# A change to a kernel

A Trainium2 kernel in Tile. Each change is traced through the code before it is run; then its result is given, and at the end why.

## The inputs

From the reference program:

~~~python
kernel_name = 'mk_adj_resnorm_d2_adj_512_2eb7de'
def setup_inputs(seed: int = 0):
    np.random.seed(seed)
    _w = jnp.asarray
    def _rec_inputs():
        import jax
        import jax.numpy as jnp
        _gk = jax.random.key(seed)
        x = -0.000929 + 1 * jax.random.normal(jax.random.fold_in(_gk, 1), (32, 512, 512), jnp.float32)
        _a = jax.random.bernoulli(jax.random.fold_in(_gk, 2), 0.03125, (512, 512))
        adj = _a.astype(jnp.int32)
        return x, adj
    x, adj = _rec_inputs()
    def _L0_gnn_setup():
        import jax, jax.numpy as jnp
        import numpy as np
        B, K, DIN, DOUT = (32, 64, 512, 512)
        key = jax.random.key(seed)
        k1, k2, k3, k4 = jax.random.split(key, 4)
        x = jax.random.normal(k1, (B, K, DIN), dtype=jnp.float32)
        adj = jax.random.randint(k2, (K, K), 0, 2, dtype=jnp.int32)
        W = jax.random.normal(k3, (DOUT, 2 * DIN), dtype=jnp.float32) * 0.02
        b = jax.random.normal(k4, (DOUT,), dtype=jnp.float32) * 0.02
        return {'x': x, 'adj': adj, 'W': W, 'b': b}
    _L0_gnn_all = _L0_gnn_setup()
    _L0_gnn_in = {k: v for k, v in _L0_gnn_all.items() if k in ('W', 'b', )}
    del _L0_gnn_all
    def _L1_gnn_setup():
        import jax, jax.numpy as jnp
        import numpy as np
        D_MODEL = 512
        NUM_HEADS = 8
        D_HEAD = D_MODEL // NUM_HEADS
        B, N = (4, 2048)
        key = jax.random.key(seed)
        ks = jax.random.split(key, 10)
        s = 1.0 / np.sqrt(D_MODEL)
        inp = {'h': jax.random.normal(ks[0], (B, N, D_MODEL), dtype=jnp.float32), 'adj': jax.random.randint(ks[1], (N, N), 0, 2, dtype=jnp.int32), 'Wq': jax.random.uniform(ks[2], (D_MODEL, D_MODEL), jnp.float32, -s, s), 'bq': jax.random.uniform(ks[3], (D_MODEL,), jnp.float32, -s, s), 'Wk': jax.random.uniform(ks[4], (D_MODEL, D_MODEL), jnp.float32, -s, s), 'bk': jax.random.uniform(ks[5], (D_MODEL,), jnp.float32, -s, s), 'Wv': jax.random.uniform(ks[6], (D_MODEL, D_MODEL), jnp.float32, -s, s), 'bv': jax.random.uniform(ks[7], (D_MODEL,), jnp.float32, -s, s), 'Wo': jax.random.uniform(ks[8], (D_MODEL, D_MODEL), jnp.float32, -s, s), 'bo': jax.random.uniform(ks[9], (D_MODEL,), jnp.float32, -s, s)}
        return inp
    _L1_gnn_all = _L1_gnn_setup()
    _L1_gnn_in = {k: v for k, v in _L1_gnn_all.items() if k in ('Wq', 'bq', 'Wk', 'bk', 'Wv', 'bv', 'Wo', 'bo', )}
    del _L1_gnn_all
    return {
        "x": x,
        "adj": adj,
        "L0_gnn_W": _L0_gnn_in["W"],
        "L0_gnn_b": _L0_gnn_in["b"],
        "L1_gnn_Wq": _L1_gnn_in["Wq"],
        "L1_gnn_bq": _L1_gnn_in["bq"],
        "L1_gnn_Wk": _L1_gnn_in["Wk"],
        "L1_gnn_bk": _L1_gnn_in["bk"],
        "L1_gnn_Wv": _L1_gnn_in["Wv"],
        "L1_gnn_bv": _L1_gnn_in["bv"],
        "L1_gnn_Wo": _L1_gnn_in["Wo"],
        "L1_gnn_bo": _L1_gnn_in["bo"],
    }
~~~

## The kernel

This version passes the check below.

~~~python
from contextlib import ExitStack
from types import SimpleNamespace
import concourse.bass as bass
import concourse.tile as tile
from concourse import mybir
from concourse.masks import make_identity
from concourse._compat import with_exitstack
FT = mybir.dt.float32
FR = mybir.dt.float32r
BF = mybir.dt.bfloat16
I32 = mybir.dt.int32
AF = mybir.ActivationFunctionType
OP = mybir.AluOpType
AX = mybir.AxisListType
P = 128
H = 8
EPS = 1e-5
BIG = 1e30
SAFE = 1e18
@with_exitstack
def gnn_attention_kernel(
    ctx: ExitStack,
    tc: tile.TileContext,
    x: bass.AP,
    adj: bass.AP,
    wiT: bass.AP,
    wjT: bass.AP,
    b0: bass.AP,
    wqT: bass.AP,
    bq: bass.AP,
    wkT: bass.AP,
    bk: bass.AP,
    wvT: bass.AP,
    bv: bass.AP,
    woT: bass.AP,
    bo: bass.AP,
    out: bass.AP,
):
    nc = tc.nc
    B, N, D = x.shape
    NC = N // P
    DC = D // P
    HP = H // 2
    HD = D // H
    Q = N // 2
    QSCALE = HD ** -0.5
    assert N == 512 and D == 512 and HD == 64
    const = ctx.enter_context(tc.tile_pool(name="const", bufs=1))
    psum = ctx.enter_context(tc.tile_pool(name="psum", bufs=2, space=bass.MemoryType.PSUM))
    dram = ctx.enter_context(tc.tile_pool(name="dram", bufs=1, space=bass.MemoryType.DRAM))
    ctx.enter_context(tc.manual_schedule())
    fast = ctx.enter_context(ExitStack())
    pools = SimpleNamespace(work=fast.enter_context(tc.tile_pool(name="work", bufs=2)))
    def work(shape, name, bufs, dtype=FT):
        return pools.work.tile(shape, dtype, name=name, bufs=bufs)
    def big():
        return work([P, 4, N], "big", 6)
    def mm_tile(bank):
        return psum.tile([P, 512], FT, name="mm" + bank, bufs=1)
    def ov_tile():
        return psum.tile([P, 512], FT, name="ov", bufs=2)
    def sc_tile():
        return psum.tile([P, 2, N], FT, name="sc", bufs=2)
    def turn_tile():
        return sc_tile()[:, 0, :]
    HA, HR = {}, {}
    XT, XA, XD, AX_T, HT, MV = {}, {}, {}, {}, {}, {}
    QT, KT, V, OT = {}, {}, {}, {}
    TX, TA, TH, TO = {}, {}, {}, {}
    def rows(ap):
        return ap.rearrange("(c p) d -> p c d", p=P)
    def load_xa(b, q):
        if q == 0:
            XA[b] = work([P, DC, N], "xa", 1)
        src = x[b].rearrange("(t p) (c q f) -> q p c t f", p=32, q=4, f=32)
        nc.sync.dma_start(XA[b][32 * q:32 * q + 32].rearrange("p c (t f) -> p c t f", f=32), src[q])
    def load_x(b):
        XT[b] = work([P, NC, D], "xh", 3)
        nc.sync.dma_start(XT[b], rows(x[b]))
    def load_row(name, src):
        t = const.tile([P, D], FT, name=name)
        nc.gpsimd.dma_start(t, bass.AP(tensor=src.tensor, offset=src.offset, ap=[[0, P], [1, D]]))
        return t
    def load_col(name, src):
        t = const.tile([P, DC], FT, name=name)
        nc.gpsimd.dma_start(t, src)
        return t
    def load_w(t, src, eng):
        eng.dma_start(t, rows(src))
        return t
    adj_i = work([P, NC, N], "big", 6, I32)
    for ic in range(NC):
        nc.sync.dma_start(adj_i[:, ic, :], adj[ic * P:(ic + 1) * P, :])
    load_x(0)
    W = {}
    def load_halves(name, src, tag, eng):
        W[name] = [work([P, 2, D], tag, 3) for _ in range(2)]
        for j in range(2):
            eng.dma_start(W[name][j], rows(src)[:, 2 * j:2 * j + 2, :])
    ident = const.tile([P, P], FT, name="ident")
    make_identity(nc, ident)
    ones = const.tile([P, P], FT, name="ones")
    nc.gpsimd.memset(ones, 1.0)
    mhalf = const.tile([P, 1], FT, name="mhalf")
    nc.gpsimd.memset(mhalf, -0.5)
    load_halves("wi", wiT, "k", nc.sync)
    load_halves("wj", wjT, "oT", nc.sync)
    for name, src in (("wv", wvT), ("wq", wqT)):
        t = load_w(work([P, NC, D], "v", 2), src, nc.sync)
        W[name] = [t[:, 0:2, :], t[:, 2:4, :]]
    load_halves("wk", wkT, "q", nc.sync)
    load_x(1)
    def load_wo():
        t = work([P, NC, D], "xh", 3)
        for h in range(4):
            for g in range(2):
                nc.sync.dma_start(t[32 * h:32 * h + 32, 2 * g:2 * g + 2], woT.rearrange("(g h r d) o -> g h d r o", g=2, h=4, r=2)[g, h])
        return t
    wo = load_wo()
    W["wo"] = [wo[:, 0:2, :], wo[:, 2:4, :]]
    adj_f = big()
    for ic in range(NC):
        nc.vector.tensor_copy(adj_f[:, ic, :], adj_i[:, ic, :])
    def turned(adj_f, t, also=None):
        for jc in range(NC):
            pt = turn_tile()
            for ic in range(NC):
                nc.tensor.transpose(pt[:, ic * P:(ic + 1) * P], adj_f[:, ic, jc * P:(jc + 1) * P], ident)
            nc.scalar.copy(t[:, jc, :], pt)
            if also is not None:
                nc.vector.tensor_copy(also[:, jc, :], pt)
        return t
    told = const.tile([P, B * 4 + 1], FT, name="told")
    adjR = const.tile([P, NC, N], FR, name="adjR")
    adjT = turned(adj_f, big(), adjR)
    deg_r = const.tile([P, N], FT, name="deg_r")
    onesR = work([P, P], "rl", 1, FR)
    nc.scalar.copy(onesR, ones)
    pd = mm_tile("a")
    for jc in range(NC):
        nc.tensor.matmul(pd, onesR, adjR[:, jc, :], start=(jc == 0), stop=(jc == NC - 1))
    deg_c = const.tile([P, NC], FT, name="deg_c")
    SPLIT = {}
    def split(b, dc):
        xs = XT[b][:, :, dc * P:(dc + 1) * P]
        hi = work([P, NC, P], "xhi", 2, FR)
        lo = work([P, NC, P], "xlo", 2, FR)
        nc.scalar.copy(hi, xs)
        nc.gpsimd.tensor_sub(lo, xs, hi.bitcast(FT))
        SPLIT[b, dc] = (hi, lo)
    def ahead(b):
        split(b, 0)
        split(b, 1)
    ahead(0)
    nc.scalar.copy(deg_r, pd)
    b0_r = load_row("b0_r", b0)
    bo_r = load_row("bo_r", bo)
    bq_c = load_col("bq_c", bq)
    bk_c = load_col("bk_c", bk)
    bv_c = const.tile([P, DC], FT, name="bv_c")
    for h in range(4):
        for g in range(2):
            nc.sync.dma_start(bv_c[32 * h:32 * h + 32, 2 * g:2 * g + 2], bv.rearrange("(g h r d) -> g h d r", g=2, h=4, r=2)[g, h])
    edge = const.tile([P, NC, N], BF, name="edge")
    def graph_forms(part):
        if part == 3:
            nc.vector.reduce_sum(deg_c, adj_f, axis=AX.X)
        elif part == 0:
            nc.vector.tensor_tensor(adj_f, adjT, adjR.bitcast(FT), op=OP.not_equal)
        elif part == 1:
            nc.vector.reduce_sum(told[:, B * 4:], adj_f.rearrange("p c i -> p (c i)"), axis=AX.X)
            nc.vector.tensor_scalar(told[:, B * 4:], told[:, B * 4:], 2.0 * SAFE, None, op0=OP.mult)
        else:
            nc.vector.tensor_scalar(edge, adjT, 0.0, None, op0=OP.not_equal)
    RING = 7
    WS = {}
    def ring_tile():
        return work([P, 2, Q], "ring", RING)
    def room(name, part):
        if name == "wq" and part == 0:
            t = work([P, DC, N], "xa", 1)
            return [t[:, 0:2, :], t[:, 2:4, :]]
        if (name, part) in (("wq", 1), ("wi", 1)):
            return [work([P, 2, N], "es", 2)]
        return [work([P, 2, N], "oT" if name == "wo" else "e", 3 if name == "wo" else 4) for _ in range(2 - part)]
    def combine(name, eng, part):
        w = W[name]
        a11, a12, a21, a22 = [w[j][:, :, Q * i:Q * i + Q] for i in range(2) for j in range(2)]
        t = room(name, part)
        t = [u[:, c].rearrange("p (c i) -> p c i", c=2) for u in t for c in range(2)]
        if part == 0:
            s1, s2, s4 = t[:3]
            eng.tensor_tensor(s1, a21, a22, op=OP.add)
            eng.tensor_tensor(s2, s1, a11, op=OP.subtract)
            eng.tensor_tensor(s4, a12, s2, op=OP.subtract)
            made = ((6, s2), (5, s1), (3, s4))
            if name == "wo":
                made += ((1, a11), (2, a12))
        else:
            s3, n22 = t[:2]
            eng.tensor_tensor(s3, a11, a21, op=OP.subtract)
            eng.tensor_scalar(n22, a22, -1.0, 1.0, op0=OP.mult, op1=OP.mult)
            made = ((7, s3), (4, n22))
        for i, u in made:
            WS[name, i] = dram.tile([P, 2, Q], FT, name=f"{name}_{i}")
            nc.sync.dma_start(WS[name, i], u)
    for name, src in (("wi", wiT), ("wj", wjT), ("wv", wvT), ("wq", wqT), ("wk", wkT)):
        WS[name, 1] = rows(src)[:, 0:2, 0:Q]
        WS[name, 2] = rows(src)[:, 2:4, 0:Q]
    KEYS, TILES = [], []
    ring = SimpleNamespace(used=0)
    def prefetch():
        while len(TILES) < min(len(KEYS), ring.used + RING) and KEYS[len(TILES)] in WS:
            t = ring_tile()
            nc.sync.dma_start(t, WS[KEYS[len(TILES)]])
            TILES.append(t)
    def take(key):
        t = TILES[ring.used]
        assert KEYS[ring.used] == key
        ring.used += 1
        return t
    def ln_stats(mv, y):
        st = work([P, 6], "st", 4)
        nc.vector.bn_stats(st, y)
        nc.vector.bn_aggr(mv[:, 0:2], st)
        nc.gpsimd.tensor_scalar(mv[:, 2:3], mv[:, 1:2], EPS, 1.0, op0=OP.add, op1=OP.mult)
        nc.gpsimd.tensor_tensor(mv[:, 3:4], mv[:, 2:3], mhalf, OP.pow)
        nc.gpsimd.tensor_scalar(mv[:, 4:5], mv[:, 0:1], mv[:, 3:4], -1.0, op0=OP.mult, op1=OP.mult)
    def ln_apply(mv, y):
        nc.scalar.activation(y, y, AF.Identity, bias=mv[:, 4:5], scale=mv[:, 3:4])
    def stats(b, half):
        for ic in range(2 * half, 2 * half + 2):
            MV[b, ic] = work([P, 5], "mv", 12)
            ln_stats(MV[b, ic], XT[b][:, ic, :])
    def apply(b, half):
        for ic in range(2 * half, 2 * half + 2):
            ln_apply(MV.pop((b, ic)), XT[b][:, ic, :])
    def l0_gather(b, dc, bank, adjT=None):
        xt = XT[b]
        if dc == 0:
            if b not in XA:
                XD[b] = big()
            AX_T[b] = big()
        if b not in XA:
            pt = turn_tile()
            for jc in range(NC):
                nc.tensor.transpose(pt[:, jc * P:(jc + 1) * P], xt[:, jc, dc * P:(dc + 1) * P], ident)
            nc.vector.tensor_mul(XD[b][:, dc, :], pt, deg_r)
        pm = mm_tile(bank)
        if adjT is None:
            parts = SPLIT.pop((b, dc))
            for w in range(2):
                for jc in range(NC):
                    nc.tensor.matmul(pm, parts[w][:, jc, :], adjR[:, jc, :],
                                     start=(w == 0 and jc == 0), stop=(w == 1 and jc == NC - 1))
        else:
            for jc in range(NC):
                nc.tensor.matmul(pm, xt[:, jc, dc * P:(dc + 1) * P], adjT[:, jc, :],
                                 start=(jc == 0), stop=(jc == NC - 1))
        nc.scalar.copy(AX_T[b][:, dc, :], pm)
        if adjT is None and dc + 2 < DC:
            split(b, dc + 2)
    def l0_turn(b, dc):
        if dc == 0:
            XD[b] = big()
        nc.vector.transpose(XD[b][:, dc, :], XA[b][:, dc, :])
        nc.gpsimd.tensor_tensor(XD[b][:, dc, :], XD[b][:, dc, :], deg_r, op=OP.mult)
    def base(b, ics):
        for ic in ics:
            y = XT[b][:, ic, :]
            nc.vector.scalar_tensor_tensor(y, b0_r, deg_c[:, ic:ic + 1], y, op0=OP.mult, op1=OP.add)
    def l0_norm(b, ic):
        y = XT[b][:, ic, :]
        if ic == 0:
            HT[b] = big()
        pt = turn_tile()
        for dc in range(DC):
            nc.tensor.transpose(pt[:, dc * P:(dc + 1) * P], y[:, dc * P:(dc + 1) * P], ident)
        nc.scalar.copy(HT[b][:, :, ic * P:(ic + 1) * P], pt.rearrange("p (c i) -> p c i", c=DC))
    def h_store(b, half):
        if half == 0:
            HR[b] = dram.tile([N, D], FT, name="hd", bufs=2)
        nc.scalar.dma_start(rows(HR[b])[:, 2 * half:2 * half + 2, :], XT[b][:, 2 * half:2 * half + 2, :])
    def h_load(b, half):
        if half == 0:
            HA[b] = work([P, DC, N], "xa", 1).rearrange("p (n c) (d i) -> p n (c d) i", n=2, d=2)
        src = HR[b].rearrange("(t p) (c q f) -> q p c t f", p=32, q=4, f=32)
        for q in range(4):
            nc.sync.dma_start(HA[b][32 * q:32 * q + 32, half].rearrange("p c (t f) -> p c t f", f=32),
                              src[q][:, :, 8 * half:8 * half + 8, :])
    def h_turn(b, half):
        if half == 0:
            HT[b] = big()
        nc.vector.transpose(HT[b][:, :, Q * half:Q * half + Q], HA[b][:, half])
    def add_bo(b, half):
        for ic in range(2 * half, 2 * half + 2):
            y = XT[b][:, ic, :]
            nc.gpsimd.tensor_add(y, y, bo_r)
    def quarter(src, j, n):
        return src[:, 2 * j:2 * j + 2, Q * n:Q * n + Q]
    def ot_quarter(b):
        return lambda j, n: OT[b, j][:, :, Q * n:Q * n + Q]
    def combos(T, b, quarters, which, part=None):
        if b not in T:
            T[b] = big().rearrange("p t (c i) -> p t c i", c=2)
        c = slice(0, Q) if part is None else slice(part * P, part * P + P)
        t1, t2, t3, t4 = [T[b][:, i, :, c] for i in range(4)]
        b11, b12, b21, b22 = [quarters(j, n)[:, :, c] for j in range(2) for n in range(2)]
        for i in which:
            dst, p, q = {1: (t1, b12, b11), 2: (t2, b22, t1), 3: (t3, b22, b12), 4: (t4, t2, b21)}[i]
            nc.gpsimd.tensor_tensor(dst, p, q, op=OP.subtract)
    GROUP = {1: "X", 2: "X", 6: "Y", 7: "Y", 4: "Y", 5: "Z", 3: "Z"}
    OPEN = {}
    NAMES = {"l0": ("wi", "wj"), "pj": ("wo",), "v": ("wv",), "q": ("wq",), "k": ("wk",)}
    def sources(kind, b):
        if kind == "l0":
            return [(lambda j, n: quarter(XD[b], j, n), TX[b] if b in TX else None),
                    (lambda j, n: quarter(AX_T[b], j, n), TA[b] if b in TA else None)]
        if kind == "pj":
            return [(ot_quarter(b), TO[b] if b in TO else None)]
        return [(lambda j, n: quarter(HT[b], j, n), TH[b] if b in TH else None)]
    def piece(kind, b, i, bank):
        g = GROUP[i]
        first = (kind, b, g) not in OPEN
        if first:
            OPEN[kind, b, g] = mm_tile(bank)
        pm = OPEN[kind, b, g]
        terms = []
        for name, (quarters, T) in zip(NAMES[kind], sources(kind, b)):
            a = {1: (0, 0), 2: (1, 0), 3: (1, 1)}.get(i)
            terms.append((take((name, i)), quarters(*a) if a else T[:, {5: 0, 6: 1, 7: 2, 4: 3}[i]]))
        for c in range(2):
            for n, (w, t) in enumerate(terms):
                for kc in range(2):
                    cut = slice(c * P, (c + 1) * P)
                    lhs, rhs = (w[:, kc, cut], t[:, kc, :]) if kind in "qk" else (t[:, kc, cut], w[:, kc, :])
                    nc.tensor.matmul(pm[:, c * Q:(c + 1) * Q], lhs, rhs, start=first,
                                     stop=(kc == 1 and n == len(terms) - 1), skip_group_check=True)
                    first = False
        prefetch()
        pm = pm.rearrange("p (c i) -> p c i", c=2)
        if i == 1:
            p1 = OPEN[kind, b, "p1"] = work([P, 2, Q], "p1", 3)
            nc.scalar.copy(p1, pm)
        p1 = OPEN[kind, b, "p1"]
        f, n = {1: (0, 0), 2: (0, 0), 6: (0, 1), 3: (0, 1), 4: (1, 0), 7: (1, 1), 5: (1, 1)}[i]
        if kind in ("l0", "pj"):
            y = XT[b]
            if i == 1:
                for n, f in ((1, 0), (1, 1), (0, 1)):
                    d = quarter(y, n, f)
                    nc.gpsimd.tensor_tensor(d, d, p1, op=OP.add)
            else:
                d = quarter(y, n, f)
                nc.vector.tensor_tensor(d, d, pm, op=OP.add)
        else:
            new = (kind, b, f, n) not in OPEN
            OPEN[kind, b, f, n] = True
            if kind == "v":
                if i == 1:
                    V[b] = work([P, NC, D], "v", 2)
                d = quarter(V[b], n, f)
                if i == 2:
                    nc.scalar.copy(d, pm)
                elif i != 1:
                    nc.vector.tensor_tensor(d, pm, p1 if new else d, op=OP.add)
                return
            T, bias = (QT, bq_c) if kind == "q" else (KT, bk_c)
            if i == 1:
                return
            if (b, f) not in T:
                T[b, f] = work([P, 2, N], kind, 3)
            d = T[b, f][:, :, Q * n:Q * n + Q]
            if i != 2 and not new:
                nc.vector.tensor_tensor(d, pm, d, op=OP.add)
                return
            for c in range(2):
                bc = bias[:, 2 * f + c:2 * f + c + 1]
                if i == 2:
                    nc.scalar.activation(d[:, c], pm[:, c, :], AF.Identity, bias=bc, scale=1.0)
                else:
                    nc.vector.scalar_tensor_tensor(d[:, c], pm[:, c, :], bc, p1[:, c, :], op0=OP.add, op1=OP.add)
    SC, E, ES, PV, RL = {}, {}, {}, {}, {}
    def scores(b, hp, kc):
        ps = sc_tile()
        for s in range(2):
            r = slice(s * HD, (s + 1) * HD)
            nc.tensor.matmul(ps[:, s, :], KT[b, hp // 2][r, hp % 2, kc * P:(kc + 1) * P],
                             QT[b, hp // 2][r, hp % 2, :], start=True, stop=True)
        SC[hp] = ps
        nc.scalar.activation(ps, ps, AF.Exp, scale=QSCALE)
    def mask(hp, kc):
        ps = SC.pop(hp)
        e = E[hp % 2, kc] = work([P, 2, N], "e", 4)
        nc.vector.tensor_tensor(e, ps, edge[:, kc:kc + 1, :].to_broadcast([P, 2, N]), op=OP.mult)
    def presum(i, kc):
        if kc == 1:
            ES[i] = work([P, 2, N], "es", 2)
            nc.gpsimd.tensor_add(ES[i], E[i, 0], E[i, 1])
        else:
            nc.vector.tensor_add(ES[i], ES[i], E[i, kc])
    def values(b, g, kc):
        if kc == 0:
            PV[g] = [ov_tile(), ov_tile()]
        for r in range(2):
            for h in range(4):
                c0 = (4 * g + h) * HD + 32 * r
                nc.tensor.matmul(PV[g][r][32 * h:32 * h + 32, :], V[b][:, kc, c0:c0 + 32], E[h // 2, kc][:, h % 2, :],
                                 start=(kc == 0), stop=(kc == NC - 1))
    def sums(g, kcs=(1,), last=1):
        if g not in RL:
            RL[g] = (sc_tile()[:, 0, :], work([P, N], "rl", 1))
        for kc in kcs:
            for h in range(4):
                src = ES[h // 2] if kc == 1 else E[h // 2, kc]
                nc.tensor.matmul(RL[g][0][32 * h:32 * h + 32, :], ones[:, :32], src[:, h % 2, :], start=(kc == 1), stop=(kc == last))
    def drain(b, g):
        j = 2 * (b * 2 + g)
        nc.scalar.activation(RL[g][1], RL[g][0], AF.Identity, accum_out=told[:, j:j + 1])
    def invert(g, part):
        c = slice(part * P, (part + 1) * P)
        nc.vector.reciprocal(RL[g][1][:, c], RL[g][1][:, c])
    def tell(b, g):
        j = 2 * (b * 2 + g) + 1
        nc.vector.reduce_sum(told[:, j:j + 1], RL.pop(g)[1], axis=AX.X)
    def scale(b, g, r, c=slice(0, N)):
        if (b, g) not in OT:
            OT[b, g] = work([P, 2, N], "oT", 3)
        nc.vector.tensor_mul(OT[b, g][:, r, c], PV[g][r][:, c], RL[g][1][:, c])
    def rest(b, g):
        return [(invert, g, c) for c in range(4)] + [(scale, b, g, 0), (scale, b, g, 1), (tell, b, g)]
    def store(b):
        nc.sync.dma_start(rows(out[b]), XT.pop(b))
    STEPS = 2 * HP
    PC, TR, GA = 1.73, 0.44, 1.9
    FLUSH = (0.0, None)
    def z(f, *a):
        return (0.0, f, *a)
    def pc(kind, b, i, bank):
        return (2 * PC if kind == "l0" else PC, piece, kind, b, i, bank)
    ORDER = (1, 2, 6, 7, 4, 5, 3)
    LATE = (5, 3, 6, 7, 4)
    def banks(n):
        return ("a", "b") if n % 2 == 0 else ("b", "a")
    def phase_a(n):
        A, K = banks(n)
        if n == B:
            return [pc("k", n - 1, i, bank) for i, bank in ((5, A), (6, K), (3, A))]
        xq, aq = lambda j, m: quarter(XD[n], j, m), lambda j, m: quarter(AX_T[n], j, m)
        g = [(GA, l0_gather, n, dc, A) for dc in range(DC)]
        k = [pc("k", n - 1, i, K) for i in LATE]
        res = []
        for i in range(DC):
            res += g[i:i + 1] + k[i:i + 1] + [z(l0_turn, n, i)]
            res += [z(base, n, ((), (0,), (1,), (2, 3))[i])]
            if i == 1:
                res += [z(combos, TX, n, xq, (1,)), z(combos, TA, n, aq, (1,))]
        return res + [z(combos, TX, n, xq, (2,)), z(combos, TA, n, aq, (2,)),
                      z(combos, TX, n, xq, (3, 4)), z(combos, TA, n, aq, (3, 4)),
                      pc("l0", n, 1, A), k[4]]
    def first():
        g = [(TR + GA, l0_gather, 0, dc, "b") for dc in range(DC)]
        half = lambda name, i: z(combine, name, nc.gpsimd if name in ("wi", "wj") else nc.vector, i)
        y = [(8 * PC / 4, plain, ic) for ic in range(NC)]
        n = [(TR, l0_norm, 0, ic) for ic in range(NC)]
        return [g[0], z(graph_forms, 3), g[1], g[2], half("wv", 0), g[3], z(base, 0, range(2)), z(base, 0, range(2, 4)), half("wv", 1),
                y[0], z(scaled, 0), half("wq", 0), half("wi", 0), y[1], z(scaled, 1), half("wq", 1), half("wi", 1), z(fold, 0), y[2], half("wk", 0), half("wj", 0),
                z(scaled, 2), n[0], y[3], half("wk", 1), half("wj", 1), n[1], (2 * PC, fold, 1), z(scaled, 3)]
    def plain(ic):
        pm = mm_tile("ab"[ic % 2])
        c = slice(ic * P, (ic + 1) * P)
        for j, (t, w) in enumerate(((XD[0], W["wi"]), (AX_T[0], W["wj"]))):
            for dc in range(DC):
                nc.tensor.matmul(pm, t[:, dc, c], w[dc // 2][:, dc % 2, :], start=(j + dc == 0), stop=(j == 1 and dc == DC - 1))
        y = XT[0][:, ic, :]
        nc.vector.tensor_add(y, y, pm)
        MV[0, ic] = work([P, 5], "mv", 12)
        ln_stats(MV[0, ic], y)
    def scaled(ic):
        ln_apply(MV.pop((0, ic)), XT[0][:, ic, :])
    def project(m, i):
        res = [pc("pj", m, i, banks(m)[1])]
        if i == 1:
            res = [z(combos, TO, m, ot_quarter(m), (1,))] + res
        if i == 2:
            res = [FLUSH] + res + [z(combos, TO, m, ot_quarter(m), (2, 3, 4))]
        return res
    def phase_b(n):
        m = n - 2
        if m < 0:
            res = []
            side = [z(add_bo, 0, i) for i in range(2)]
            A, K = banks(n)
            for i, bank in ((2, A), (6, K), (5, A), (7, K), (4, K), (3, A)):
                res.append(pc("l0", n, i, bank))
                if i == 4:
                    res += [z(stats, n, 0)]
                if i in (2, 6):
                    res += [z(combine, "wo", nc.vector, int(i == 6))]
                res += side[:1]
                side = side[1:]
            return res + [z(apply, n, 0), z(stats, n, 1), (TR, l0_norm, n, 0), (TR, l0_norm, n, 1)]
        A = banks(n)[0]
        l0 = {i: pc("l0", n, i, A) for i in ORDER}
        return [l0[2], *project(m, 1), l0[6], *project(m, 2), l0[7], z(add_bo, n - 1, 0), *project(m, 6), l0[4], z(stats, n, 0),
                *project(m, 7), z(between, apply, n, 0), z(between, h_store, n, 0), z(h_load, n, 0), l0[5], z(add_bo, n - 1, 1), *project(m, 4),
                z(h_turn, n, 0), l0[3], z(stats, n, 1), *project(m, 5)]
    def phase_c(n):
        m = n - 2
        norm = [(TR, l0_norm, n, ic) for ic in range(NC)]
        h = lambda j, i: quarter(HT[n], j, i)
        A, K = banks(n)
        v, q, k = [{i: pc(kind, n, i, bank) for i in ORDER} for kind, bank in (("v", A), ("q", K), ("k", A))]
        if m < 0:
            res = [v[1]] + ([z(apply, n, 1)] if n else []) + [q[1], v[2], norm[2], norm[3], z(combos, TH, n, h, (1, 2)), k[1],
                                                             z(combos, TH, n, h, (3, 4)), q[2], k[2]]
        else:
            res = [v[1], *project(m, 3), z(apply, n, 1), z(h_store, n, 1), z(stats, m, 0), v[2], z(stats, m, 1),
                   q[1], z(h_load, n, 1), k[1], z(apply, m, 0), q[2], z(between, h_turn, n, 1), z(apply, m, 1), z(store, m),
                   z(combos, TH, n, h, (1, 2)), z(combos, TH, n, h, (3, 4)), k[2]]
        side = []
        if n == 0:
            side = [z(graph_forms, 2), None, z(graph_forms, 0), None, z(graph_forms, 1)]
        for i in LATE:
            for f in q[i], v[i]:
                res += [f] + [g for g in side[:1] if g]
                side = side[1:]
                if i in (6, 7) and n < B - 1:
                    res += [z(load_xa, n + 1, 2 * (i == 7) + (f is v[i]))]
            if i == 3 and 0 < n < B - 1:
                res += [z(load_x, n + 1)]
            if i == 7 and n + 1 < B:
                res += [z(ahead, n + 1)]
        return res
    def fold(part):
        if part == 0:
            bv_w = OPEN["fold"] = work([P, DC, P], "rl", 1)
            for dc in range(DC):
                nc.vector.tensor_scalar(bv_w[:, dc, :], ones, bv_c[:, dc:dc + 1], None, op0=OP.mult)
        else:
            pd = ov_tile()
            for dc in range(DC):
                nc.tensor.matmul(pd, OPEN["fold"][:, dc, :], W["wo"][dc // 2][:, dc % 2, :], start=(dc == 0), stop=(dc == DC - 1))
            nc.vector.tensor_add(bo_r, bo_r, pd)
    def by_steps(todo, half=None):
        total, done, at, res = sum(f[0] for f in todo), 0.0, 0, []
        half = total / 2 if half is None else half
        for step in range(STEPS):
            res.append([])
            upto = half * (step + 1) / 4 if step < 4 else half + (total - half) * (step - 3) / 4
            while at < len(todo) and (done < upto - 1e-6 or step == STEPS - 1):
                res[-1].append(todo[at])
                done += todo[at][0]
                at += 1
        return res
    def last_steps():
        m = B - 2
        A, K = banks(B)
        p = {i: pc("pj", m, i, K if i in (6, 7, 4) else A) for i in ORDER}
        c = [z(combos, TO, m, ot_quarter(m), (1, 2)), z(combos, TO, m, ot_quarter(m), (3, 4))]
        own = [(4 * GA, last_part, c, 0) for c in range(2)]
        k = [pc("k", B - 1, i, K) for i in (7, 4)]
        return [[z(last_load), k[0], FLUSH, c[0], p[1], c[1], k[1]], [p[2], p[6]], [p[5], p[7], z(add_bo, B - 1, 0), z(add_bo, B - 1, 1)],
                [p[3]], [p[4]], [own[0], z(stats, m, 0), z(stats, m, 1)], [own[1], z(apply, m, 0), z(apply, m, 1), z(store, m)], []]
    def run(f):
        f[1](*f[2:])
    def between(f, *a):
        f(*a)
    ACC = {}
    def last_load():
        t = load_wo()
        W["wo"] = [t[:, 0:2, :], t[:, 2:4, :]]
    def last_part(c, half=None, ic=None):
        if c == 0:
            if half == 0:
                ACC[0], ACC[1] = mm_tile("a"), mm_tile("b")
            else:
                ACC[ic] = sc_tile()[:, 0, :]
        for ic in (range(2 * half, 2 * half + 2) if ic is None else (ic,)):
            if c == 0:
                nc.tensor.matmul(ACC[ic], ident, XT[B - 1][:, ic, :], start=True, stop=False)
            nc.tensor.matmul(ACC[ic], OT[B - 1, c // 2][:, c % 2, ic * P:(ic + 1) * P], W["wo"][c // 2][:, c % 2, :],
                             start=False, stop=(c == 3))
    def last_rows(ic):
        y = XT[B - 1][:, ic, :]
        mv = work([P, 5], "mv", 12)
        ln_stats(mv, ACC[ic])
        nc.scalar.activation(y, ACC[ic], AF.Identity, bias=mv[:, 4:5], scale=mv[:, 3:4])
        nc.sync.dma_start(rows(out[B - 1])[:, ic, :], y)
    def flags():
        nc.vector.reduce_sum(tot, told, axis=AX.X)
        pd = ov_tile()
        nc.tensor.matmul(pd[:, 0:1], ones, tot, start=True, stop=True)
        nc.vector.tensor_scalar(tot, pd[:, 0:1], SAFE, None, op0=OP.is_lt)
        nc.vector.tensor_scalar(again, tot, -1.0, 1.0, op0=OP.mult, op1=OP.add)
    PERIODS = [first() + phase_c(0) + phase_a(1)]
    half = None
    for n in range(1, B):
        todo = phase_b(n) + phase_c(n) + phase_a(n + 1)
        if n < B - 1:
            half = sum(f[0] for f in todo) / 2
        PERIODS += [by_steps(todo, half)]
    PERIODS += [last_steps()]
    for f in PERIODS[0] + [f for p in PERIODS[1:] for todo in p for f in todo]:
        if f[1] is piece:
            KEYS.extend((name, f[4]) for name in NAMES[f[2]])
    tot = const.tile([P, 1], FT, name="tot")
    again = const.tile([P, 1], I32, name="again")
    for f in PERIODS[0]:
        run(f)
        if f[1] is combine:
            prefetch()
    due = []
    for n in range(1, B + 1):
        b = n - 1
        alone = b == B - 1
        size = 1 if alone else 2
        for step in range(0, STEPS, size):
            g, kc = divmod(step, NC)
            extra = []
            for i in range(2):
                scores(b, 2 * g + i, kc)
            for f in due:
                values(*f)
            for i in range(2):
                mask(2 * g + i, kc)
            todo = [f for todo in PERIODS[n][step:step + size] for f in todo]
            while todo and todo[0][1] is between:
                run(todo.pop(0))
            if due and due[-1][2] == NC - 1:
                pb, pg = due[-1][:2]
                sums(pg, *(((1, 3), 3) if pb == B - 1 else ()))
                drain(pb, pg)
                extra = rest(pb, pg)
            due = [(b, g, kc + i) for i in range(size)]
            late = [(presum, i, c) for _, _, c in due if c > 0 for i in range(2)]
            if alone:
                if kc > 2 - g:
                    late = []
            else:
                for i in range(2):
                    scores(b, 2 * g + i, kc + 1)
                for f in late if kc > 0 else []:
                    if f[2] == kc:
                        f[0](*f[1:])
                late = [(mask, 2 * g + i, kc + 1) for i in range(2)] + extra[-1:] + [f for f in late if f[2] > kc]
                for f in extra[:-1] if extra else late[:1]:
                    f[0](*f[1:])
                late, extra = late[0 if extra else 1:], []
            for f in todo:
                if f is FLUSH:
                    some = len(extra)
                else:
                    if f[1] is l0_norm:
                        for g in late:
                            g[0](*g[1:])
                        late = []
                    run(f)
                    some = 0 if f[0] == 0.0 else len(extra) if step == 0 and alone else max(1, round(f[0] / PC))
                    if f[1] is piece and f[2] == "l0" and f[4] == 3:
                        some = 0
                if some:
                    for g in late[:1] + extra[:some]:
                        g[0](*g[1:])
                    late, extra = late[1:], extra[some:]
            for g in late + extra:
                g[0](*g[1:])
    sums(1, (1, 2), 3)
    values(B - 1, 1, 3)
    sums(1, (3,), 3)
    drain(B - 1, 1)
    for ic in range(NC):
        c = slice(ic * P, (ic + 1) * P)
        invert(1, ic)
        scale(B - 1, 1, 0, c)
        scale(B - 1, 1, 1, c)
        if ic < 2:
            last_part(0, 1, ic + 2)
            last_part(1, 1, ic + 2)
        last_part(2, ic=ic)
        last_part(3, ic=ic)
        if ic > 0:
            last_rows(ic - 1)
    tell(B - 1, 1)
    last_rows(NC - 1)
    flags()
    fast.close()
    flag = nc.values_load(again[0:1, 0:1], min_val=0, max_val=1)
    with tc.If(flag > 0), tc.tile_pool(name="general", bufs=1) as pools.work:
        wi, wj, wv, wq, wk, wo = [load_w(work([P, DC, D], f"w{i}", 1), src, nc.sync)
                                  for i, src in enumerate((wiT, wjT, wvT, wqT, wkT, woT))]
        adj_i = work([P, NC, N], "big", 6, I32)
        nc.sync.dma_start(adj_i, rows(adj))
        adj_f = big()
        nc.vector.tensor_copy(adj_f, adj_i)
        adj_t = turned(adj_f, work([P, NC, N], "adj_t", 1))
        pd = mm_tile("a")
        for jc in range(NC):
            nc.tensor.matmul(pd, ones, adj_t[:, jc, :], start=(jc == 0), stop=(jc == NC - 1))
        nc.scalar.copy(deg_r, pd)
        bias_m = work([P, NC, N], "bias_m", 1)
        nc.vector.tensor_scalar(bias_m, adj_i, 0.0, -BIG, op0=OP.is_equal, op1=OP.mult)
        any_c = work([P, NC], "any_c", 1)
        nan_c = work([P, NC], "nan_c", 1)
        nc.vector.reduce_max(any_c, bias_m, axis=AX.X)
        nc.vector.tensor_scalar(any_c, any_c, 0.0, None, op0=OP.is_equal)
        nc.vector.reciprocal(nan_c, any_c)
        nc.vector.tensor_scalar(nan_c, nan_c, 0.0, None, op0=OP.mult)
        bq_s = work([P, DC], "bq_s", 1)
        nc.vector.tensor_scalar(bq_s, bq_c, QSCALE, None, op0=OP.mult)
        def product(terms):
            pm = mm_tile("a")
            for i, (lhs, rhs) in enumerate(terms):
                nc.tensor.matmul(pm, lhs, rhs, start=(i == 0), stop=(i == len(terms) - 1))
            return pm
        with tc.For_i(0, B, 1) as b:
            g = "general"
            xt = XT[g] = work([P, NC, D], "xh", 1)
            nc.sync.dma_start(xt, x[bass.ds(b, 1)].rearrange("o (c p) d -> p (o c) d", p=P))
            for dc in range(DC):
                l0_gather(g, dc, "b", adj_t)
            base(g, range(2))
            base(g, range(2, 4))
            for ic in range(NC):
                c = slice(ic * P, (ic + 1) * P)
                pm = product([(src[:, dc, c], w[:, dc, :]) for src, w in ((XD[g], wi), (AX_T[g], wj)) for dc in range(DC)])
                nc.vector.tensor_add(xt[:, ic, :], xt[:, ic, :], pm)
            for half in range(2):
                stats(g, half)
                apply(g, half)
            for ic in range(NC):
                l0_norm(g, ic)
            for half in range(2):
                add_bo(g, half)
            V[g] = work([P, NC, D], "v", 1)
            for ic in range(NC):
                c = slice(ic * P, (ic + 1) * P)
                nc.vector.tensor_copy(V[g][:, ic, :], product([(HT[g][:, dc, c], wv[:, dc, :]) for dc in range(DC)]))
            for hp in range(HP):
                c = slice(hp * P, (hp + 1) * P)
                qt, kt = work([P, N], "q", 1), work([P, N], "k", 1)
                for t, w, bias, by in ((qt, wq, bq_s, QSCALE), (kt, wk, bk_c, 1.0)):
                    pm = product([(w[:, dc, c], HT[g][:, dc, :]) for dc in range(DC)])
                    nc.scalar.activation(t, pm, AF.Identity, bias=bias[:, hp:hp + 1], scale=by)
                OT[g, hp] = work([P, N], "oT", HP)
                for qb in range(NC):
                    ps = sc_tile()
                    pr = work([P, 2, N], "pr", 1)
                    sm = work([P, 8], "sm", 1)
                    pT = work([P, 2, NC, P], "pT", 1)
                    for s in range(2):
                        r = slice(s * HD, (s + 1) * HD)
                        nc.tensor.matmul(ps[:, s, :], qt[r, qb * P:(qb + 1) * P], kt[r, :], start=True, stop=True)
                    for s in range(2):
                        nc.vector.tensor_tensor_reduce(pr[:, s, :], ps[:, s, :], bias_m[:, qb, :], 1.0, -3.0e38,
                                                       OP.add, OP.max, sm[:, s:s + 1])
                    nc.vector.tensor_scalar(sm[:, 2:4], sm[:, 0:2], -1.0, nan_c[:, qb:qb + 1],
                                            op0=OP.mult, op1=OP.add)
                    for s in range(2):
                        nc.scalar.activation(pr[:, s, :], pr[:, s, :], AF.Exp, bias=sm[:, 2 + s:3 + s], scale=1.0,
                                             accum_out=sm[:, 4 + s:5 + s])
                    nc.vector.reciprocal(sm[:, 6:8], sm[:, 4:6])
                    for s in range(2):
                        nc.vector.tensor_scalar(pr[:, s, :], pr[:, s, :], sm[:, 6 + s:7 + s], None, op0=OP.mult)
                        pt = mm_tile("b")
                        for kc in range(NC):
                            nc.tensor.transpose(pt[:, kc * P:(kc + 1) * P], pr[:, s, kc * P:(kc + 1) * P], ident)
                        nc.vector.tensor_copy(pT[:, s].rearrange("p c i -> p (c i)"), pt)
                    pm = ov_tile()
                    for kc in range(NC):
                        for s in range(2):
                            c0 = hp * P + s * HD
                            nc.tensor.matmul(pm[s * HD:(s + 1) * HD, :P], V[g][:, kc, c0:c0 + HD], pT[:, s, kc, :],
                                             start=(kc == 0), stop=(kc == NC - 1))
                    nc.scalar.copy(OT[g, hp][:, qb * P:(qb + 1) * P], pm[:, :P])
            for ic in range(NC):
                c = slice(ic * P, (ic + 1) * P)
                pm = product([(OT[g, hp][:, c], wo[:, hp, :]) for hp in range(HP)])
                nc.vector.tensor_add(xt[:, ic, :], xt[:, ic, :], pm)
            for half in range(2):
                stats(g, half)
                apply(g, half)
            nc.sync.dma_start(out[bass.ds(b, 1)].rearrange("o (c p) d -> p (o c) d", p=P), XT.pop(g))
def kernel(**inputs):
    import numpy as _np
    import concourse.bacc as _bacc
    import concourse.tile as _tile
    from concourse import mybir as _mybir
    from concourse.bass_utils import run_bass_kernel_spmd as _run
    a = {k: _np.asarray(v) for k, v in inputs.items()}
    D = a["x"].shape[-1]
    W = a["L0_gnn_W"]
    laid = {
        "x": a["x"],
        "adj": a["adj"],
        "wiT": W[:, :D].T,
        "wjT": W[:, D:].T,
        "b0": a["L0_gnn_b"],
        "wqT": a["L1_gnn_Wq"].T,
        "bq": a["L1_gnn_bq"].reshape(-1, 128).T,
        "wkT": a["L1_gnn_Wk"].T,
        "bk": a["L1_gnn_bk"].reshape(-1, 128).T,
        "wvT": a["L1_gnn_Wv"].T,
        "bv": a["L1_gnn_bv"],
        "woT": a["L1_gnn_Wo"].T,
        "bo": a["L1_gnn_bo"],
    }
    nc = _bacc.Bacc("TRN2", target_bir_lowering=False, num_devices=1)
    arrays, args = {}, []
    for name, v in laid.items():
        v = _np.ascontiguousarray(v)
        arrays[f"in_{name}_dram"] = v
        args.append(nc.dram_tensor(f"in_{name}_dram", v.shape, _mybir.dt.from_np(v.dtype), kind="ExternalInput").ap())
    args.append(nc.dram_tensor("out_0_dram", a["x"].shape, _mybir.dt.float32, kind="ExternalOutput").ap())
    with _tile.TileContext(nc) as tc:
        gnn_attention_kernel(tc, *args)
    r = _run(nc, [arrays], core_ids=[0])
    return r.results[0]["out_0_dram"]
~~~

## The check

Each version is built for the chip and then run in the instruction-level simulator with its race detector on. The run must end, and the outputs must be finite and agree with the reference within bounds. A version can fail by a data race, a semaphore race, a deadlock, NaN or inf, wrong values, a read of memory that it has not written, or a refusal by the build. The simulator fills memory that was never written with NaN and refuses most reads of bytes that still belong to an earlier tile. Tile gives a tile its slot at its first write; tiles of one tag take their slots in the order in which the code first writes them, while other ready work may be reordered; a deadlock over slots is found when the kernel is built. The race detector takes semaphore waits and drains, with what follows from them, as order. Queue order serves between TensorE's matmuls and transposes, except in the row-tile case below; on another engine it does not order a compute instruction's write after an earlier compute instruction's read, whatever the distance. It also counts as data races, when nothing orders them, two engines on one PSUM bank and 32-partition quadrant, reads included; two matmuls from different row tiles of one tiling mode into one bank and quadrant; and two Pool instructions in which different Q7 cores both read or both write the same 16 partitions, the cores being counted from each operand's start partition. A wait on an engine's compute instruction covers its earlier compute instructions. Most reads of SBUF or PSUM bytes last written under another tensor's name are refused, padding included.

## Change 1, to the kernel above

~~~diff
--- before.py
+++ after.py
@@ -269,11 +269,11 @@
         for ic in ics:
             y = XT[b][:, ic, :]
             nc.vector.scalar_tensor_tensor(y, b0_r, deg_c[:, ic:ic + 1], y, op0=OP.mult, op1=OP.add)
-    def l0_norm(b, ic):
+    def l0_norm(b, ic, bank=None):
         y = XT[b][:, ic, :]
         if ic == 0:
             HT[b] = big()
-        pt = turn_tile()
+        pt = mm_tile(bank) if bank else turn_tile()
         for dc in range(DC):
             nc.tensor.transpose(pt[:, dc * P:(dc + 1) * P], y[:, dc * P:(dc + 1) * P], ident)
         nc.scalar.copy(HT[b][:, :, ic * P:(ic + 1) * P], pt.rearrange("p (c i) -> p c i", c=DC))
@@ -491,15 +491,13 @@
             res = []
             side = [z(add_bo, 0, i) for i in range(2)]
             A, K = banks(n)
-            for i, bank in ((2, A), (6, K), (5, A), (7, K), (4, K), (3, A)):
+            for i, bank in ((2, A), (6, K), (5, A), (7, K), (3, A), (4, K)):
                 res.append(pc("l0", n, i, bank))
-                if i == 4:
-                    res += [z(stats, n, 0)]
-                if i in (2, 6):
-                    res += [z(combine, "wo", nc.vector, int(i == 6))]
+                if i == 3:
+                    res += [z(stats, n, 1)]
                 res += side[:1]
                 side = side[1:]
-            return res + [z(apply, n, 0), z(stats, n, 1), (TR, l0_norm, n, 0), (TR, l0_norm, n, 1)]
+            return res + [z(apply, n, 1), z(stats, n, 0), z(apply, n, 0), (TR, l0_norm, n, 0, A), (TR, l0_norm, n, 1, K)]
         A = banks(n)[0]
         l0 = {i: pc("l0", n, i, A) for i in ORDER}
         return [l0[2], *project(m, 1), l0[6], *project(m, 2), l0[7], z(add_bo, n - 1, 0), *project(m, 6), l0[4], z(stats, n, 0),
@@ -507,13 +505,13 @@
                 z(h_turn, n, 0), l0[3], z(stats, n, 1), *project(m, 5)]
     def phase_c(n):
         m = n - 2
-        norm = [(TR, l0_norm, n, ic) for ic in range(NC)]
         h = lambda j, i: quarter(HT[n], j, i)
         A, K = banks(n)
+        norm = {ic: (TR, l0_norm, n, ic) for ic in (2, 3)}
         v, q, k = [{i: pc(kind, n, i, bank) for i in ORDER} for kind, bank in (("v", A), ("q", K), ("k", A))]
         if m < 0:
-            res = [v[1]] + ([z(apply, n, 1)] if n else []) + [q[1], v[2], norm[2], norm[3], z(combos, TH, n, h, (1, 2)), k[1],
-                                                             z(combos, TH, n, h, (3, 4)), q[2], k[2]]
+            wo = [z(combine, "wo", nc.vector, i) for i in range(2)] if n == 1 else []
+            res = [v[1], q[1], v[2], norm[2], norm[3], z(combos, TH, n, h, (1, 2)), k[1], *wo[:1], z(combos, TH, n, h, (3, 4)), q[2], *wo[1:], k[2]]
         else:
             res = [v[1], *project(m, 3), z(apply, n, 1), z(h_store, n, 1), z(stats, m, 0), v[2], z(stats, m, 1),
                    q[1], z(h_load, n, 1), k[1], z(apply, m, 0), q[2], z(between, h_turn, n, 1), z(apply, m, 1), z(store, m),
@@ -627,6 +625,8 @@
             todo = [f for todo in PERIODS[n][step:step + size] for f in todo]
             while todo and todo[0][1] is between:
                 run(todo.pop(0))
+            if not due:
+                run(todo.pop(0))
             if due and due[-1][2] == NC - 1:
                 pb, pg = due[-1][:2]
                 sums(pg, *(((1, 3), 3) if pb == B - 1 else ()))
@@ -637,6 +637,11 @@
             if alone:
                 if kc > 2 - g:
                     late = []
+                if g == 1 and kc == 0:
+                    for f in extra[:-1]:
+                        f[0](*f[1:])
+                    extra = extra[-1:]
+                hold = False
             else:
                 for i in range(2):
                     scores(b, 2 * g + i, kc + 1)
@@ -646,19 +651,17 @@
                 late = [(mask, 2 * g + i, kc + 1) for i in range(2)] + extra[-1:] + [f for f in late if f[2] > kc]
                 for f in extra[:-1] if extra else late[:1]:
                     f[0](*f[1:])
-                late, extra = late[0 if extra else 1:], []
+                late, extra, hold = late[0 if extra else 1:], [], bool(extra) and g == 1
             for f in todo:
                 if f is FLUSH:
                     some = len(extra)
                 else:
-                    if f[1] is l0_norm:
-                        for g in late:
-                            g[0](*g[1:])
-                        late = []
                     run(f)
                     some = 0 if f[0] == 0.0 else len(extra) if step == 0 and alone else max(1, round(f[0] / PC))
                     if f[1] is piece and f[2] == "l0" and f[4] == 3:
                         some = 0
+                    if some and hold:
+                        some, hold = 0, False
                 if some:
                     for g in late[:1] + extra[:some]:
                         g[0](*g[1:])
~~~

### Trace

1. Hunks in order.
   - `l0_norm` gains `bank`; with one it transposes into `mma`/`mmb` (one slot each) in place of an `sc` tile (two slots).
   - `phase_b` for n = 1: pieces run 2, 6, 5, 7, 3, 4. `stats(n, 1)` follows piece 3, both applies come at the end, norms 0 and 1 go to banks A and K, and the two `combine("wo")` calls leave.
   - `phase_c`: `norm` becomes a dict of 2 and 3. `apply(n, 1)` leaves, and the `combine("wo")` calls arrive for n = 1 (tags `oT`, `xh`).
   - Main loop: one item is run early when `due` is empty.
   - Last batch: `extra[:-1]` is emitted at once at g = 1, kc = 0.
   - `hold` is added, and the flush of `late` before `l0_norm` is removed.

2. Do the statistics still see finished rows? `d = quarter(y, n, f)` selects row half n. The map `{1: (0, 0), 2: (0, 0), 6: (0, 1), 3: (0, 1), 4: (1, 0), 7: (1, 1), 5: (1, 1)}` is (f, n). Half 1 therefore receives 6, 3, 7 and 5; half 0 receives 2 and 4. Piece 1's `p1` additions were issued in `phase_a(1)`. `stats(n, 1)` after piece 3 has 6, 5, 7 and 3 behind it, and `stats(n, 0)` after piece 4 has 2 and 4. `apply(n, 1)` pops MV entries that exist. Each row half is complete when read.

3. Does the new piece order break the running sums in PSUM? `GROUP` puts 6, 7, 4 in Y and 5, 3 in Z. The old order 2, 6, 5, 7, 4, 3 and the new one both keep 6→7→4 and 5→3, so every partial sum read is the same. For n = 1, `banks(1)` is ("b", "a"): X and Z are on b, Y on a. `first` alone clears a group's bits, and Y and Z are in different banks. `KEYS` is built from the same `PERIODS` that are run, so the assertion in `take` follows the new order.

4. Banks for the norms. `l0_norm(1, 0, A)` takes mmb after piece 3, Z's last reader; `l0_norm(1, 1, K)` takes mma after piece 4, Y's last reader. Then `v[1]` opens on b and `q[1]` on a, after each norm's scalar copy. Each tile is [128, 512] fp32, 2048 bytes, one bank, and `pt.rearrange("p (c i) -> p c i", c=DC)` divides 512 into 4 × 128. Tile orders the single slot's owners, so no two engines meet there.

5. Does dropping the flush leave an `sc` tile without a slot? Two scores for kc+1 hold both `sc` slots, each until its own mask has been emitted, and norms 2 and 3 still call `turn_tile()`. Numbers for period 1: `phase_b` 21.64, `phase_c` 28.56, `phase_a(2)` 19.71, total 69.91; half is 34.955 and a quarter of that 8.739.
   - Step 0 gets pieces 2, 6, 5 (10.38).
   - Step 1 gets 7, 3, 4 (20.76).
   - Step 2 gets the applies, norm 0, norm 1, v1, q1, v2 (26.83).
   - Step 3 begins with norm 2 and norm 3.

   The loop joins steps 2 and 3 into one `todo`. There g = 0, kc = 2, `due` held kc 0 and 1, so `extra` is empty and `hold` false. The first mask is emitted by `late[:1]` before the loop. Norm 0 has `some = max(1, round(0.44 / 1.73))` = 1 and emits the second mask after itself, needing no `sc` tile. Norm 2 comes four costed items later, with both `sc` slots released earlier in program order.

6. Other `sc` users under `hold`. It is set only at g = 1 with `extra`, where both masks wait one more item. The second half of period 1 has no norm. For n ≥ 2, `phase_c` has none, and gathers take `turn_tile` only `if b not in XA`, while `load_xa` supplies batches 1 to 31. Period 0 has no pending masks. The remaining work is emitted by `for g in late + extra` at the step's end, so values in the next step still find `E` written. Nothing else asks for an `sc` slot in that window.

7. Does the loop variable `g` spoil the new tests? `for g in late[:1] + extra[:some]` rebinds it, but `divmod` restores it each step and both `g == 1` tests precede that rebinding. The tuple assignment evaluates `bool(extra)` before `extra` is emptied.

8. The moved `combine("wo")`. Part 0 takes two `oT` tiles and part 1 one, of three slots. Both run in the joined steps 2 and 3, before `rest(0, 0)` at step 4 makes `OT[0, 0]`. Both wj tiles were last read in period 0. Part 1 fits in the third slot; `OT[0, 0]` follows the stores of part 0, which releases its tiles. Source `wo` holds one of three `xh` slots beside `XT[0]` and `XT[1]`. `load_x(2)` is emitted at `i == 3` of `LATE`, after both combines, so the slot is released by earlier instructions.

9. Are the wo products ready for the ring? The first wo key is `project(0, 1)` in `phase_b(2)`. The combines are before k[2] of period 1, with all late pieces and `phase_a(2)` in between, each calling `prefetch()`. `KEYS[...] in WS` is true long before `take` reaches it. The DRAM writes precede the ring reads in program order and Tile waits on them.

10. The early item. `due` is empty only at n = 1, step 0; `todo[0]` is l0 piece 2, on bank b. It remains first in key order and needs no mask.

11. Last batch. At step 4, `extra` is `rest(31, 0)`. After `drain`, the four inverts and two scales run at once, `tell` later, before `sums(1, ...)` needs the sole `rl` slot. `OT[31, 0]` takes the third `oT` slot beside `OT[30, 0]` and `OT[30, 1]`. `PV[0]` is complete, because values for kc = 3 were issued earlier in that step.

12. HT readers. v1 and v2 read columns 0 to 255, from norms 0 and 1; `combos(TH, ...)` comes after norms 2 and 3. The `big` tile for `HT[1]` is still taken after the last l0 piece. Every operand stays legal: transposes write PSUM and ScalarE reads it, as the Trainium skill's PSUM page allows.

13. Weighing: no step found a fault. The riskiest access is norm 2's `sc` tile without the flush; `late[:1]` plus norm 0's `some` of 1 releases both slots first. The forecast is a pass.

Verdict before the run: it passes the check (chance of passing: 91 in 100).

### Result

The version passed the check. It also gave the right result on a Trainium2 chip.

## Why change 1 passed

A near version deadlocked:

~~~text
DeadlockException: Deadlock detected!
Tile mma_988 (needed by I-989, InstMatmult from kernel.py::278) is waiting for a slot of tag 'mma' (without tag= or offset=, a tile's tag is its name) of pool 'psum' (bufs=1); all of that tag's slots are held by mma_972.
Tile ring_1008 (needed by I-1009, InstDMACopy from kernel.py::215) is waiting for a slot of tag 'ring' (without tag= or offset=, a tile's tag is its name) of pool 'work' (bufs=7); all of that tag's slots are held by ring_853, ring_855, ring_880, ring_882, ring_966, ring_977, ring_985.
If the tiles on a line above must be live at the same time, raise bufs= for their tag or give some of them another tag.
[cut]
~~~

From that version to this one:

~~~diff
--- before.py
+++ after.py
@@ -508,5 +508,5 @@
         h = lambda j, i: quarter(HT[n], j, i)
         A, K = banks(n)
-        norm = {ic: (TR, l0_norm, n, ic, None if n == 0 else K if ic == 2 else A) for ic in (2, 3)}
+        norm = {ic: (TR, l0_norm, n, ic) for ic in (2, 3)}
         v, q, k = [{i: pc(kind, n, i, bank) for i in ORDER} for kind, bank in (("v", A), ("q", K), ("k", A))]
         if m < 0:
~~~

The easiest place to break was `norm = {ic: (TR, l0_norm, n, ic) for ic in (2, 3)}`. With no bank, norms 2 and 3 of batch 1 transpose into `turn_tile()`, an `sc` tile with two slots.

The near version passed `K if ic == 2 else A`. For n = 1, `banks(n)` gives A = "b" and K = "a". In `res = [v[1], q[1], v[2], norm[2], norm[3], ...` piece `q[1]` opens group X on `mma`, which has `bufs=1`, and `q[2]` still reads and adds to that tile. `q[2]` comes after norm 2. Norm 2 then asks for `mma` while its holder can be released only by a later instruction. The message says so: `mma_988` waits and `mma_972` holds the slot. That `mma_972` is the q tile is likely, not named. The `ring` line is likely a consequence: the prefetched weight tiles belong to pieces queued behind norm 2.

Norms 0 and 1 may use A and K because both come before `v[1]` and `q[1]` and after the last l0 piece. On the `sc` path both masks come first: `late[:1]` emits one, norm 0 the other. The rule on slots comes from the check's text and the message.

The trace in hindsight. Step 5 decided it, with step 4: norms 2 and 3 draw on `sc`, whose two masks are emitted before them, and norms 0 and 1 leave `mma` and `mmb` before the v and q groups open. The costs 21.64, 28.56, 19.71 and 69.91 recount as stated.

Step 5 is false in one count: "Norm 2 comes four costed items later". After norm 0 come norm 1, `v[1]`, `q[1]` and `v[2]`, so four lie between and norm 2 is the fifth; the conclusion stands.

The result settles the doubt about dropping the flush of `late`, and the moved `combine("wo")` of steps 8 and 9. The trace did not remark that `q[1]` holds `mma` open across norms 2 and 3.

To carry over. When a transpose is moved to a single-slot accumulator tag, list which accumulation groups are open on that bank at its place in the issue order, and check that the holder's last reader comes earlier.
